# A change to a kernel

A Trainium2 kernel in raw Bass. Each change is traced through the code before it is run; then its result is given, and at the end why.

## The inputs

From the reference program:

~~~python
kernel_name = 'mk_decoder_postln_d2_seqx_r4_792e1f'
~~~

The reference program's inputs, by name, type and shape:

~~~text
x: float32 [8, 256, 256]
ctx_768: float32 [8, 256, 192]
L0_attn_W_qkv: float32 [256, 768]
L0_attn_b_qkv: float32 [768]
L0_attn_W_vconv: float32 [256, 3]
L0_xattn_Wv: float32 [128, 256]
L0_xattn_bv: float32 [128]
L0_xattn_Wt: float32 [128, 192]
L0_xattn_bt: float32 [128]
L0_ffn_w1_w: float32 [1024, 256]
L0_ffn_w1_s: float32 [1024]
L0_ffn_w2_w: float32 [1024, 256]
L0_ffn_w2_s: float32 [1024]
L0_ffn_h1_w: float32 [1024, 1024]
L0_ffn_h1_s: float32 [1024]
L0_ffn_h2_w: float32 [1024, 1024]
L0_ffn_h2_s: float32 [1024]
L0_ffn_w3_w: float32 [256, 1024]
L0_ffn_w3_s: float32 [256]
L1_attn_Wqkv: float32 [768, 256]
L1_attn_bqkv: float32 [768]
L1_attn_Wout: float32 [256, 256]
L1_attn_bout: float32 [256]
L1_attn_proj: float32 [16, 16, 64]
L1_xattn_Wq: float32 [256, 256]
L1_xattn_bq: float32 [256]
L1_xattn_Wk: float32 [192, 256]
L1_xattn_bk: float32 [256]
L1_xattn_Wv: float32 [192, 256]
L1_xattn_bv: float32 [256]
L1_xattn_Wo: float32 [256, 256]
L1_xattn_bo: float32 [256]
L1_ffn_gate_w: float32 [256, 8]
L1_ffn_w1: float32 [8, 256, 1024]
L1_ffn_b1: float32 [8, 1024]
L1_ffn_w2: float32 [8, 1024, 256]
L1_ffn_b2: float32 [8, 256]
~~~

## The kernel

This version passes the check below. Parts that the changes do not touch are left out, as marked.

~~~python
from contextlib import ExitStack
import numpy as np
import concourse.bass as bass
from concourse import mybir
F32 = mybir.dt.float32
F32R = mybir.dt.float32r
U32 = mybir.dt.uint32
ALU = mybir.AluOpType
ACT = mybir.ActivationFunctionType
AX = mybir.AxisListType
P = 128
B, S, D = 8, 256, 256
DC = 192
TT = S // P
NT = B * TT
KC = D // P
CK = DC // 2
HID = 1024
FC = HID // P
NH, DH, M = 16, 16, 64
NE = 8
SB = 512
NSB = B * S // SB
BPS = SB // S
# ... lines 25 to 27 left out
MASKED = -2.0 ** 126
CW = 1024
# ... lines 30 to 36 stand in the diff
NPIECE = 2 * KC + 2 * FC + 2
BR = BT // P
# ... lines 39 to 44 stand in the diff
class Line:
    def __init__(self, e, own):
        self.e, self.own, self.n, self.met = e, own, 0, {}
    def wait_ge(self, sem, value):
        if value > self.met.get(id(sem), 0):
            self.e.wait_ge(sem, value)
            self.met[id(sem)] = value
    def mark(self, made):
        made.then_inc(self.own, 1)
        self.n += 1
    def wait_own(self):
        self.wait_ge(self.own, self.n)
class Use:
    def __init__(self, bank, filled, full, drained, turn):
        self.ap, self.filled, self.full, self.drained, self.turn = bank, filled, full, drained, turn
        self.done = turn + 1
# ... lines 61 to 63 left out
        for step, r in enumerate(range(at) if isinstance(at, int) else at):
            order.append((first + r, prio if isinstance(prio, int) else prio[step], first, n, name, step, args))
    return [x[4:] for x in sorted(order)]
def ab_steps():
    items = [(0, 0, "X", (0,), 1), (5, 0, "RC", (), 1), (0, 0, "WQ", (), 1)]
# ... lines 69 to 74 left out
def de_steps():
    items = [(0, 5, "CN", (b,), 1) for b in range(B - BPS, B)]
    for b in range(B):
# ... lines 78 to 82 left out
        items += [(d + 5 + 4 * c, 5, "DDR", (b, c), 1) for c in range(KC)]
        items.append((d + 10, 5, "DFIN", (b,), 4))
# ... lines 85 to 91 stand in the diff
def g_steps():
    return in_rounds([(b, 0, "SUM", (b,), 3) for b in range(B)])
AB, DE, FS, GS = ab_steps(), de_steps(), f_steps(), g_steps()
def bank_order():
    every, low, held, upper, wide = range(8), range(6), range(6, 8), range(4, 8), range(8, 10)
# ... lines 97 to 99 left out
    for name, step, args in AB:
# ... lines 101 to 106 left out
    for name, step, args in DE:
# ... lines 108 to 117 left out
        elif name in ("DDR", "EDR"):
# ... lines 119 to 125 left out
        elif name == "PAIR" and args[1] % 2:
            out.append((("E", "a", args[0], args[1] // 2), upper))
# ... lines 128 to 135 stand in the diff
            out.append((("F", "h", j, q), low))
        elif step == 2 and q == 0:
            out.append((("F", "y", j), held))
    return out
def build(nc, a, out):
    ctx, mid, early, late = ExitStack(), ExitStack(), ExitStack(), ExitStack()
    first_pieces, dw_scope, part, fpart, cpart = (ExitStack() for _ in range(5))
    with ctx:
        def sem(name):
            return ctx.enter_context(nc.semaphore(name))
        def sb(name, shape, dt=F32, scope=ctx, side="left"):
            return scope.enter_context(nc.sbuf_tensor(name, shape, dt, side=side))
        def hilo(name, shape, scope, side="left"):
            return [sb(f"{name}_{n}", shape, F32R, scope, side) for n in ("hi", "lo")]
        def ring(n, make):
            return [make(i) for i in range(n)]
        psum = ctx.enter_context(nc.psum_tensor("bank", [P, 8 * 512], F32))
        banks = [psum[:, i * 512:(i + 1) * 512] for i in range(8)] + [psum[:, i * 1024:(i + 1) * 1024] for i in range(2)]
        filled, drained = [sem(f"filled{i}") for i in range(10)], [sem(f"drained{i}") for i in range(10)]
        fills, turns, nth, use, turns_before = [0] * 10, [0] * 10, {}, {}, {}
# ... lines 156 to 165 left out
        x_tok = sb("x_tok", [P, NT, D])
        ident = sb("ident", [P, P])
        ones = sb("ones", [P, P])
        minus_half = sb("minus_half", [P, 4])
# ... lines 170 to 172 left out
        before = sb("before", [P, P], F32R)
        ones_r = sb("ones_r", [P, P], F32R)
        seen = sb("seen", [P, NE], F32R)
        codes = sb("codes", [P, NT, TOPK], U32)
# ... lines 177 to 182 stand in the diff
                                             for n in ("var", "pow", "scale", "x", "xhi"))
# ... lines 184 to 187 left out
        ctx_t = ring(2, lambda i: hilo(f"ctx{i}", [CK, 2, S], mid))
# ... lines 189 to 194 stand in the diff
        def xt(b):
# ... lines 196 to 201 left out
        mask_a = sb("mask_a", [P, P], F32, early)
        bqkv = sb("bqkv", [P, 6], F32, early)
        wconv = sb("wconv", [P, KC, 3], F32, early)
        wraw = ring(3, lambda i: sb(f"wraw{i}", [P, CW], F32, first_pieces, "right"))
# ... lines 206 to 221 left out
        rn = ring(4, lambda i: sb(f"rn{i}", [P, 4], F32, early))
# ... lines 223 to 229 stand in the diff
        s_xdve, s_xpool, s_wqkv, s_bw, s_before = sem("xdve"), sem("xpool"), sem("wqkv"), sem("bw"), sem("before")
        s_const, s_rtmem, s_none, s_vz = sem("const"), sem("rtmem"), sem("none"), sem("vz")
        s_u, s_conv, s_nm, s_phi = sem("a_u"), sem("a_conv"), sem("a_nm"), sem("a_phi")
        s_ctx, s_rn, s_dg = sem("ctx"), sem("b_rn"), sem("b_dg")
        s_piece = sem("piece")
# ... lines 235 to 241 left out
        hf = ring(2, lambda i: sb(f"hf{i}", [P, SB], F32, late, "right"))
        sg = ring(2, lambda i: sb(f"sg{i}", [P, SB], F32, late, "right"))
# ... lines 244 to 246 left out
        first_pieces.close()
# ... lines 248 to 264 stand in the diff
        mask_d = sbp("mask_d", [P, 3 * P])
# ... lines 266 to 271 stand in the diff
        low_e = sbp("lowE", [P, 2 * TT])
        shift_e = ring(3, lambda i: sbp(f"shiftE{i}", [P, 2 * TT, S]))
        prob_e = [stage_room[:, i * 4 * S:(i + 1) * 4 * S].rearrange("p (i k s) -> p i k s", i=2, k=TT) for i in range(3)]
# ... lines 275 to 281 stand in the diff
        mid.close()
        scale_e = float(DH) ** -0.5
        lim = CLAMP / scale_e
        l_db, l_eb = sem("l_db"), sem("l_eb")
        s_dwo, s_ew = sem("dwo"), sem("ew")
        s_xb, s_cthi = {k: sem(f"xb_{k}") for k in "DE"}, {k: sem(f"ct_hi_{k}") for k in "DE"}
        s_vone, s_prob = sem("ones"), sem("e_prob")
# ... lines 289 to 308 stand in the diff
        ycs = [sb(f"yc{b}", [P, TOPK, TT, D], F32, cpart, "right") for b in range(B)]
        cpart.close()
        l_w1, l_w2 = ring(4, lambda i: sem(f"l_w1{i}")), ring(4, lambda i: sem(f"l_w2{i}"))
        l_xg, l_bc = ring(4, lambda i: sem(f"l_xg{i}")), sem("l_bc")
        w_y = ring(3, lambda i: sem(f"w_y{i}"))
        l_yc = ring(B, lambda i: sem(f"l_yc{i}"))
        s_frow, s_fw, s_codes, s_slots, s_tok = (sem(f"f_{n}") for n in ("row", "w", "codes", "slots", "tok"))
        s_xghi, s_w1hi, s_w2hi, s_w1lo, s_w2lo, s_w2lp = (sem(f"f_{n}") for n in ("xghi", "w1hi", "w2hi", "w1lo", "w2lo", "w2lp"))
        s_gh, s_y = sem("f_gh"), sem("f_y")
        w_out = sem("w_out")
# ... lines 319 to 325 left out
        def transposes(pe, parts):
            for dst, src in parts:
                n = src.shape[0]
                made = pe.e.transpose(dst, src, ident[0:n, 0:n])
            return made
# ... lines 331 to 345 left out
        def ln_pow(pool, fam, b):
            _, _, rstd = ln[fam][b % 2]
# ... lines 348 to 350 left out
        def ln_scale(dve, fam, b):
            _, mv, rstd = ln[fam][b % 2]
            dve.wait_ge(s_pow[fam], b + 1)
            dve.e.scalar_tensor_tensor(out=mv[:, :, 0], in0=mv[:, :, 0], scalar=-1.0, in1=rstd[:, :], op0=ALU.mult,
                                       op1=ALU.mult).then_inc(s_scale[fam], 1)
        def ln_apply(act, fam, k, r):
            _, mv, rstd = ln[fam][k % 2]
# ... lines 358 to 361 left out
                                        bias=mv[:, t, 0:1])
# ... lines 363 to 369 stand in the diff
        def ln_hi(act, fam, b, hi):
            u = use[fam, "x", b]
            act.wait_ge(u.filled, u.full)
            act.e.activation(hi, u.ap[:, :].rearrange("p (c t) -> p c t", c=KC), ACT.Identity).then_inc(s_xhi[fam], 1)
        def ln_lo(dve, fam, b, hi, lo):
            u = use[fam, "x", b]
            dve.wait_ge(s_xhi[fam], b + 1)
            dve.e.tensor_tensor(lo, u.ap[:, :].rearrange("p (c t) -> p c t", c=KC), f(hi), ALU.subtract).then_inc(u.drained, 1)
# ... lines 378 to 409 left out
        def add_seen(line, b):
            u = use["E", "r", b]
            line.wait_ge(u.filled, u.full)
            line.wait_ge(s_seen, b)
            line.wait_ge(s_rb, b + 1)
# ... lines 415 to 420 stand in the diff
            return w2raw[j % 4][:, q * PAIR * D:(q + 1) * PAIR * D].rearrange("p (k n) -> p k n", k=PAIR)
        def pool_program(pool):
            def split(pair, raw, done):
                pool.mark(pool.e.tensor_scalar(pair[0], raw, 1.0, 0.0, ALU.mult, ALU.add))
                pool.wait_own()
                pool.e.tensor_tensor(pair[1], raw, f(pair[0]), ALU.subtract).then_inc(done, 1)
# ... lines 427 to 442 left out
            for name, step, args in AB:
                if name == "X" and args[0] >= 2:
                    b, = args
                    pool.wait_ge(l_xt[b % 2], 16 * (b // 2 + 1))
                    split([x[:, :, b * S:(b + 1) * S] for x in (xt_hi, xt_lo)], xraw[b % 2][:, :, :], s_xpool)
                elif name == "RC":
# ... lines 449 to 454 stand in the diff
                    for i, (pair, src) in enumerate(((wv_b, "B_wv"), (wt_b, "B_wt"))):
                        pool.wait_ge(l_stage[1 - i], 16)
# ... lines 457 to 501 left out
            last = use["C", "y", B - 1]
# ... lines 503 to 508 left out
            for name, step, args in DE:
# ... lines 510 to 535 left out
                elif name == "EFIN":
# ... lines 537 to 541 left out
                        set_shares(pool, b)
# ... lines 543 to 550 stand in the diff
                                    slot_codes, bass.IndirectOffsetOnAxis(ap=slot[b % 2][:, t, j:j + 1], axis=0),
                                    codes[:, b * TT + t, j:j + 1], None).then_inc(w_codes[b % 2], 16)
            def gather(dst, rows, index, done):
# ... lines 554 to 595 stand in the diff
                        split_w(n + AHEAD)
                elif step == 3:
                    u = use["F", "y", j]
                    pool.wait_ge(s_slots, 1)
# ... lines 600 to 607 left out
        def sync_program(sp):
            def load(dst, src, done):
                sp.e.dma_start(dst, src).then_inc(done, 16)
# ... lines 611 to 614 left out
            for name, step, args in AB:
                if name == "X":
                    b, = args
                    if b >= 2:
                        sp.wait_ge(*((s_xdve, b - 1) if b < 4 else (s_xpool, b - 3)))
                    load(xraw[b % 2][:, :, :], a["xT"][:, :, b * S:(b + 1) * S], l_xt[b % 2])
                    if b == 0:
# ... lines 622 to 624 left out
                        load(wconv[:, :], a["A_wconv"], l_ab)
# ... lines 626 to 632 stand in the diff
                    sp.wait_ge(s_wqkv, 3)
# ... lines 634 to 637 left out
                elif name == "RC":
# ... lines 639 to 641 left out
                    load(block_no[:, :], a["block_no"], l_rt)
# ... lines 643 to 650 stand in the diff
                    load(ctx_raw[b % 2][:, :, :], a["ctxT"][:, :, b * S:(b + 1) * S], l_ctx[b % 2])
            wait_xt(sp, "B", B - 1)
# ... lines 653 to 661 left out
            last = use["C", "y", B - 1]
# ... lines 663 to 674 left out
            sp.wait_ge(s_ew, 1)
            load(staged(1, a["E_wk"]), a["E_wk"], l_stage[1])
            sp.wait_ge(s_dwo, 1)
# ... lines 678 to 683 stand in the diff
                for part, (src, done) in enumerate(((qk_hi, s_qkhi), (qk_lo, s_qklo))):
                    sp.wait_ge(done, n + 1)
# ... lines 686 to 689 left out
                sp.wait_ge(w_qk[which], 16 * 8 * (b + 1))
                if b >= 2:
                    old = use["E", "s", b - 2, PAIRS - 1]
                    sp.wait_ge(old.filled, old.full)
                load(f((q_e if which else k_e)[b % 2]).rearrange("p j s -> p (j s)"),
                     held.rearrange("i r (d j) s -> (i r d) (j s)", j=4), l_qk[b % 2])
            for name, step, args in DE:
                b = args[0]
                if name == "EPRE" and step == 0:
                    sp.wait_ge(s_ctx, B + b - 1)
# ... lines 700 to 708 stand in the diff
                for k in range(TOPK):
                    load(ycs[b][:, k, :, :], y_rows.rearrange("(k b t p) d -> k b p t d", k=TOPK, b=B, t=TT)[k, b], l_yc[b])
            for name, step, (b,) in GS:
                if step == 2:
# ... lines 713 to 719 stand in the diff
        def tensor_program(pe):
            for name, step, args in AB:
                if name == "A":
                    b, = args
                    ub = {k: use["A", k, b] for k in "qkvscupo"}
                    if step == 0:
                        wait_x(pe, b)
                        for n, k in enumerate("vqk"):
                            u = ub[k]
                            hi, lo = (third(w, k) for w in wqkv)
                            pe.wait_ge(s_wqkv, n + 1)
                            pe.wait_ge(u.drained, u.turn)
                            for c in range(KC):
                                col = slice(c * P, (c + 1) * P)
                                made = product(pe, u.ap[:, c * S:(c + 1) * S],
                                               [((hi[:, i, col], lo[:, i, col]), x) for i, x in enumerate(xt(b))])
# ... lines 736 to 743 stand in the diff
                        for j, (qt, kt) in enumerate(((0, 0), (1, 0), (1, 1))):
# ... lines 745 to 886 left out
            for name, step, args in DE:
# ... lines 888 to 977 left out
                elif name == "PAIR" and step == 0:
# ... lines 979 to 982 left out
                    for t in range(TT):
                        for i in range(2):
                            rows = slice(i * 4 * DH, (i + 1) * 4 * DH)
# ... lines 986 to 1041 left out
            for i in (8, 9):
                pe.wait_ge(drained[i], turns_before["F"][i])
            u = use["F", "n"]
# ... lines 1045 to 1057 stand in the diff
            block_x(0)
# ... lines 1059 to 1064 stand in the diff
                    u, ux = use["F", "h", j, q], use["F", "x", j]
                    pe.wait_ge(ux.drained, ux.done)
                    pe.wait_ge(s_w1lo, n + 1)
                    pe.wait_ge(u.drained, u.turn)
# ... lines 1069 to 1090 left out
        def scalar_program(act):
            act.wait_ge(s_const, 1)
            act.e.activation(small_a[0][:, 8:12], minus_half[:, :], ACT.Exp)
            for name, step, args in AB:
# ... lines 1095 to 1144 left out
                elif name == "B":
                    b, = args
# ... lines 1147 to 1153 stand in the diff
                            act.wait_ge(old.filled, old.full)
# ... lines 1155 to 1158 left out
                            act.wait_ge(old.filled, old.full)
                        for i, (ps, bias) in enumerate(halves):
# ... lines 1161 to 1167 stand in the diff
                            act.wait_ge(old.filled, old.full)
# ... lines 1169 to 1219 left out
            for name, step, args in DE:
# ... lines 1221 to 1287 left out
                elif name == "EFIN":
# ... lines 1289 to 1297 left out
                    elif step == 5:
                        r = rt[b % 2]
                        act.wait_ge(s_rm, b + 1)
                        for t in range(TT):
# ... lines 1302 to 1307 stand in the diff
                if n >= 4:
                    old = use["F", "h", *divmod(n - 4, NQ)]
                    act.wait_ge(old.filled, old.full)
                act.e.activation(w1[n % 4][0][:, :, :], w1_cols(j, q), ACT.Identity).then_inc(s_w1hi, 1)
                act.wait_ge(l_w2[j % 4], 16 * (j // 4 + 1))
                act.wait_ge(s_y, n - 5)
                act.e.activation(w2[n % 6][0][:, :, :], w2_cols(j, q), ACT.Identity).then_inc(s_w2hi, 1)
            def block_x(j):
                u = use["F", "x", j]
                act.wait_ge(u.filled, u.full)
                if j >= 2:
                    old = use["F", "h", j - 2, NQ - 1]
                    act.wait_ge(old.filled, old.full)
                act.e.activation(xgt[j % 2][0][:, :, :], u.ap[:, :].rearrange("p (c t) -> p c t", c=KC), ACT.Identity).then_inc(s_xghi, 1)
# ... lines 1322 to 1342 left out
        def vector_program(dve):
            def x_split(b):
                raw = xraw[b % 2]
                hi, lo = (x[:, :, b * S:(b + 1) * S] for x in (xt_hi, xt_lo))
# ... lines 1347 to 1354 left out
            for name, step, args in AB:
# ... lines 1356 to 1364 left out
                elif name == "A":
# ... lines 1366 to 1382 left out
                    elif step == 1:
# ... lines 1384 to 1387 left out
                        dve.wait_own()
# ... lines 1389 to 1395 stand in the diff
                            dve.wait_ge(old.filled, old.full)
                        dve.e.scalar_tensor_tensor(out=ndiag_a[b % 2][:, :, :], in0=u.ap[:, :].rearrange("p (t k) -> p t k", t=TT)[:, :, 0:P],
                                                   scalar=-1.0, in1=ident[:, None, :].to_broadcast([P, TT, P]), op0=ALU.mult,
                                                   op1=ALU.mult).then_inc(u.drained, 1)
# ... lines 1400 to 1440 left out
            def into_hidden(s, part, o, done):
                hi, lo = hid[part % 2]
# ... lines 1443 to 1517 left out
            def finish(stage, step, b):
                if step == 0:
                    u = use[stage, "c", b]
                    dve.wait_ge(s_cthi[stage], b + 1)
                    hi, lo = cT2[stage]
# ... lines 1523 to 1536 left out
            for name, step, args in DE:
# ... lines 1538 to 1582 left out
                elif name == "EFIN":
# ... lines 1584 to 1596 left out
                    elif step == 6:
# ... lines 1598 to 1606 left out
                        dve.mark(made)
# ... lines 1608 to 1613 stand in the diff
                        dve.wait_own()
# ... lines 1615 to 1622 left out
                    elif step == 7:
# ... lines 1624 to 1633 left out
                        dve.mark(dve.e.tensor_reduce(rank[:, :, 0:TOPK], ohr, AX.X, ALU.add))
# ... lines 1635 to 1646 stand in the diff
            for i in range(1, NE):
# ... lines 1648 to 1659 left out
            dve.mark(dve.e.scalar_tensor_tensor(out=row_stats[:, 2:3], in0=row_stats[:, 0:1], scalar=float(XPB), in1=row_no[:, :],
                                                op0=ALU.mult, op1=ALU.add))
# ... lines 1662 to 1705 stand in the diff
                        block_x(j + 1)
# ... lines 1707 to 1712 left out
                    dve.e.tensor_tensor(lo[:, :, :], src, f(hi[:, :, :]), ALU.subtract).then_inc(s_gh, 1)
                elif step == 2 and q == NQ - 1:
                    u = use["F", "y", j]
                    dve.wait_ge(s_y, n + 1)
                    dve.wait_ge(w_y[j % 3], 16 * BR * (j // 3))
                    dve.e.tensor_tensor(ysb[j % 3][:, :, :], u.ap[:, :].rearrange("p (t d) -> p t d", t=BR),
                                        w2raw[j % 4][:, None, FC * D:W2C].to_broadcast([P, BR, D]), ALU.add).then_inc(u.drained, 1)
            for name, step, (b,) in GS:
                if step == 0:
                    dve.wait_ge(l_yc[b], 32)
                    dve.wait_ge(s_x["E"], b + 1)
                    dve.wait_ge(s_sh, B)
                    for k in range(TOPK):
                        dve.wait_own()
# ... lines 1727 to 1736 left out
        def _(e):
            tensor_program(Line(e, own["pe"]))
        @block.scalar
        def _(e):
            scalar_program(Line(e, own["act"]))
        @block.vector
        def _(e):
            vector_program(Line(e, own["dve"]))
        @block.gpsimd
        def _(e):
            pool_program(Line(e, own["pool"]))
        @block.sync
        def _(e):
            sync_program(Line(e, None))
def kernel(**inputs):
# ... lines 1752 to 1754 left out
    def rows(w, n=P):
# ... lines 1756 to 1814 left out
    aps = {k: nc.dram_tensor(f"in_{k}", arrays[f"in_{k}"].shape, mybir.dt.from_np(arrays[f"in_{k}"].dtype),
                             kind="ExternalInput").ap() for k in laid}
# ... lines 1817 to 1820 left out
~~~

## The check

Each version is built for the chip and then run in the instruction-level simulator with its race detector on. The run must end, and the outputs must be finite and agree with the reference within bounds. A version can fail by a data race, a semaphore race, a deadlock, NaN or inf, wrong values, a read of memory that it has not written, or a refusal by the build. The simulator fills memory that was never written with NaN and refuses most reads of bytes that still belong to an earlier tile. The race detector takes semaphore waits and drains, with what follows from them, as order. Queue order serves between TensorE's matmuls and transposes, except in the row-tile case below; on another engine it does not order a compute instruction's write after an earlier compute instruction's read, whatever the distance. It also counts as data races, when nothing orders them, two engines on one PSUM bank and 32-partition quadrant, reads included; two matmuls from different row tiles of one tiling mode into one bank and quadrant; and two Pool instructions in which different Q7 cores both read or both write the same 16 partitions, the cores being counted from each operand's start partition. A wait on an engine's compute instruction covers its earlier compute instructions. Most reads of SBUF or PSUM bytes last written under another tensor's name are refused, padding included.

## Change 1, to the kernel above

~~~diff
--- before.py
+++ after.py
@@ -30,7 +30,8 @@
 TOPK = 2
 BT = 256
 XPB = B * S // BT
-NBK = (TOPK * B * S - NE) // BT + NE
+NMORE = (TOPK * B * S - NE) // BT
+NBK = NE + NMORE
 NONE = 1 << 20
 PAIRS = NH // 2
 QUADS = NH // 4
@@ -39,6 +40,7 @@
 PAIR = 2
 NQ = FC // PAIR
 AHEAD = 2
+CODES_AT = (1, 0)
 W1C, W2C = KC * HID + FC, FC * D + D
 def f(ap):
     return ap.bitcast(F32)
@@ -85,7 +87,7 @@
         items.append((e - 6, 5, "EPRE", (b,), (0, 1, 2, 7)))
         items += [(e + p, (0, 1, 2), "PAIR", (b, p), (0, 2, 4)) for p in range(PAIRS)]
         items += [(e + 8 + 4 * c, 5, "EDR", (b, c), 1) for c in range(KC)]
-        items.append((e + 13, 5, "EFIN", (b,), (0, 1, 2, 4, 4, 5, 7, 8)))
+        items.append((e + 13, 5, "EFIN", (b,), (0, 1, 2, 4, 4, 5, 7, 8, 9)))
     return in_rounds(items)
 def f_steps():
     return in_rounds([(NQ * j + q, 0, "BLK", (j, q), 4 if q == NQ - 1 else 3) for j in range(NBK) for q in range(NQ)])
@@ -128,8 +130,10 @@
         elif name in ("DFIN", "EFIN"):
             key = {0: "c", 1: "o", 3: "x", 5: "l", 7: "r"}.get(step)
             out += [((name[0], key, *args), upper)] if key else []
-    out += [(("F", "n"), low), (("F", "i"), low), (("F", "x", 0), low)]
+    out += [(("F", "n"), low), (("F", "x", 0), low)]
     for name, step, (j, q) in FS:
+        if (step, j, q) == (0, *CODES_AT):
+            out.append((("F", "i"), low))
         if step == 0 and q == NQ - 2 and j + 1 < NBK:
             out.append((("F", "x", j + 1), low))
         if step == 0:
@@ -177,6 +181,8 @@
         block_no = sb("block_no", [P, NBK])
         row_no = sb("row_no", [P, 1])
         none_t = sb("none", [P, (NE * B * S + BT) // P], U32)
+        zeros = sb("zeros", [P, D])
+        slot = ring(2, lambda i: sb(f"slot{i}", [P, TT, TOPK], U32))
         ln = {k: [(sb(f"ln{k}_stats{i}", [P, TT, 6]), sb(f"ln{k}_mv{i}", [P, TT, 2]), sb(f"ln{k}_rstd{i}", [P, TT]))
                   for i in range(2)] for k in "ABCDE"}
         s_var, s_pow, s_scale, s_x, s_xhi = ({k: sem(f"ln{k}_{n}") for k in "ABCDE" if n != "xhi" or k != "E"}
@@ -189,6 +195,7 @@
         stage_room = sb("staging", [P, 2 * KC * 3 * D], F32, mid)
         staging = [stage_room[:, i * KC * 3 * D:(i + 1) * KC * 3 * D] for i in range(2)]
         x_rows = nc.dram_tensor("x_rows", (B * S, D), F32, kind="Internal").ap()
+        x_slots = nc.dram_tensor("x_slots", (NE * B * S, D), F32, kind="Internal").ap()
         y_rows = nc.dram_tensor("y_rows", (TOPK * B * S, D), F32, kind="Internal").ap()
         split_qk = ring(2, lambda i: nc.dram_tensor(f"split_qk{i}", (2, 2, 4, 4 * DH, KC * S), F32, kind="Internal").ap())
         slot_codes = nc.dram_tensor("slot_codes", (NE * B * S + BT, 1), U32, kind="Internal").ap()
@@ -223,7 +230,7 @@
         dgt = ring(2, lambda i: sb(f"dgt{i}", [P, TT, P], F32, early))
         rec = ring(2, lambda i: sb(f"recB{i}", [P, TT, S], F32, early))
         early.close()
-        l_ident, l_ab, l_mask, l_wqkv = sem("l_ident"), sem("l_ab"), sem("l_mask"), ring(3, lambda i: sem(f"l_wqkv{i}"))
+        l_ident, l_ab, l_wqkv = sem("l_ident"), sem("l_ab"), ring(3, lambda i: sem(f"l_wqkv{i}"))
         l_xt, l_x, l_stage = ring(2, lambda i: sem(f"l_xt{i}")), ring(2, lambda i: sem(f"l_x{i}")), ring(2, lambda i: sem(f"l_stage{i}"))
         l_ctx, l_piece = ring(2, lambda i: sem(f"l_ctx{i}")), ring(3, lambda i: sem(f"l_piece{i}"))
         l_rt, w_empty = sem("l_rt"), sem("w_empty")
@@ -248,17 +255,7 @@
         l_ffn, s_hid, s_dw = sem("l_ffn"), sem("hid"), sem("dw")
         sbp = lambda name, shape, dt=F32: sb(name, shape, dt, part, "right")
         xd = [sbp(f"xd_{n}", [P, KC, S], F32R) for n in ("hi", "lo")]
-        xe = [sbp(f"xe_{n}", [P, KC, S], F32R) for n in ("hi", "lo")]
         v_d = sbp("v_d", [P, TT, NH, 32])
-        v_e = ring(2, lambda i: sbp(f"v_e{i}", [P, TT, NH, 32]))
-        acc = {k: sbp(f"acc_{k}", [P, 2, S]) for k in "DE"}
-        rin2 = {k: sbp(f"rin_{k}", [P, NH]) for k in "DE"}
-        ctok2 = {k: sbp(f"ctxtok_{k}", [P, TT, D]) for k in "DE"}
-        cT2 = {k: [sbp(f"ctxT_{k}_{n}", [P, KC, S], F32R) for n in ("hi", "lo")] for k in "DE"}
-        eq, ek = hilo("eq", [P, KC, D], part, "right"), hilo("ek", [CK, 2, D], part, "right")
-        ev, eo = hilo("ev", [CK, 2, D], part, "right"), hilo("eo", [P, KC, D], part, "right")
-        ebq, ebk = sbp("ebq", [P, KC]), sbp("ebk", [P, KC])
-        ebv, ebo = sbp("ebv", [P, D]), sbp("ebo", [P, D])
         dwo = [sbp(f"dwo_{n}", [P, KC, D], F32R) for n in ("hi", "lo")]
         proj = sbp("proj", [P, PAIRS, P])
         dbias, dbv, dbo = sbp("dbias", [P, 2 * KC]), sbp("dbv", [P, D]), sbp("dbo", [P, D])
@@ -266,6 +263,16 @@
         qk_d = sbp("qkD", [P, KC, 2, S])
         feat = ring(2, lambda i: sbp(f"feat{i}", [P, 2, 2, S]))
         aw = ring(4, lambda i: sbp(f"aw{i}", [P, 2, 3 * P]))
+        acc, ctok2, cT2, rin2 = {}, {}, {}, {}
+        for k in "DE":
+            acc[k], ctok2[k], rin2[k] = sbp(f"acc_{k}", [P, 2, S]), sbp(f"ctxtok_{k}", [P, TT, D]), sbp(f"rin_{k}", [P, NH])
+            cT2[k] = [sbp(f"ctxT_{k}_{n}", [P, KC, S], F32R) for n in ("hi", "lo")]
+        xe = [sbp(f"xe_{n}", [P, KC, S], F32R) for n in ("hi", "lo")]
+        v_e = ring(2, lambda i: sbp(f"v_e{i}", [P, TT, NH, 32]))
+        eq, ek = hilo("eq", [P, KC, D], part, "right"), hilo("ek", [CK, 2, D], part, "right")
+        ev, eo = hilo("ev", [CK, 2, D], part, "right"), hilo("eo", [P, KC, D], part, "right")
+        ebq, ebk = sbp("ebq", [P, KC]), sbp("ebk", [P, KC])
+        ebv, ebo = sbp("ebv", [P, D]), sbp("ebo", [P, D])
         qk_raw, qk_hi, qk_lo = sbp("qk_raw", [P, KC, S]), sbp("qk_hi", [P, KC, S], F32R), sbp("qk_lo", [P, KC, S], F32R)
         q_e, k_e = ([x[:, i, :].rearrange("p (j s) -> p j s", j=PAIRS) for i in range(2)] for x in (xt_hi, xt_lo))
         top_e = ring(2, lambda i: sbp(f"topE{i}", [P, 2 * TT]))
@@ -275,7 +282,6 @@
         xtf = sbp("xtf", [P, KC, S])
         rt = ring(2, lambda i: sbp(f"route{i}", [P, TT, 13, NE]))
         ridx = ring(2, lambda i: sbp(f"ridx{i}", [P, TT, NE], U32))
-        slot = ring(2, lambda i: sbp(f"slot{i}", [P, TT, TOPK], U32))
         both = ring(2, lambda i: sbp(f"both{i}", [P, TT, NE], F32R))
         part.close()
         dw_scope.close()
@@ -289,20 +295,26 @@
         s_qkhi, s_qklo, w_qk, l_qk = sem("e_qkhi"), sem("e_qklo"), ring(2, lambda i: sem(f"w_qk{i}")), ring(2, lambda i: sem(f"l_qk{i}"))
         s_rm, s_re, s_rf, s_rb, s_rs, s_sh = (sem(f"r_{n}") for n in ("m", "e", "f", "b", "s", "sh"))
         s_seen, s_slot = sem("r_seen"), sem("r_slot")
+        w_slots = sem("w_slots")
         w_rows, w_codes = ring(2, lambda i: sem(f"w_rows{i}")), ring(2, lambda i: sem(f"w_codes{i}"))
         sbf = lambda name, shape, dt=F32: sb(name, shape, dt, fpart, "right")
-        w1raw, w2raw = ring(4, lambda i: sbf(f"w1raw{i}", [P, W1C])), ring(4, lambda i: sbf(f"w2raw{i}", [P, W2C]))
-        w1 = ring(4, lambda i: hilo(f"w1{i}", [P, KC, PAIR * P], fpart, "right"))
-        w2 = ring(6, lambda i: hilo(f"w2{i}", [P, PAIR, D], fpart, "right"))
+        w1raw, w2raw, w1, w2 = [], [], [], []
+        for i in range(6):
+            if i < 4:
+                w1raw.append(sbf(f"w1raw{i}", [P, W1C]))
+                w2raw.append(sbf(f"w2raw{i}", [P, W2C]))
+                w1.append(hilo(f"w1{i}", [P, KC, PAIR * P], fpart, "right"))
+            w2.append(hilo(f"w2{i}", [P, PAIR, D], fpart, "right"))
         xg = ring(4, lambda i: sbf(f"xg{i}", [P, BR, D]))
         xgt = ring(2, lambda i: hilo(f"xgT{i}", [P, KC, BT], fpart, "right"))
         gf = ring(2, lambda i: sbf(f"gf{i}", [P, PAIR * BT]))
         gh = ring(4, lambda i: hilo(f"gh{i}", [P, PAIR, BT], fpart, "right"))
         ysb = ring(3, lambda i: sbf(f"yblock{i}", [P, BR, D]))
         counts, ends, past = sbf("counts", [P, NE]), sbf("ends", [P, NE]), sbf("past", [P, NE])
-        expert_of, row_stats, row_i = sbf("expert_of", [P, NBK]), sbf("row_stats", [P, 4]), sbf("row_i", [P, 1], U32)
-        wrow_i = sbf("wrow_i", [P, NBK], U32)
-        block_codes, block_codes_f = sbf("block_codes", [NBK, BT], U32), sbf("block_codes_f", [NBK, BT])
+        expert_of, row_stats, row_i = sbf("expert_of", [P, NMORE]), sbf("row_stats", [P, 4]), sbf("row_i", [P, 1], U32)
+        wrow_i = sbf("wrow_i", [P, NMORE], U32)
+        block_codes = [sbf("first_codes", [NE, BT], U32), sbf("more_codes", [NMORE, BT], U32)]
+        block_codes_f = [sbf("first_codes_f", [NE, BT]), sbf("more_codes_f", [NMORE, BT])]
         code_f, token_f = sbf("code_f", [P, BR * NBK]), sbf("token_f", [P, BR * NBK])
         slot_i, token_i = sbf("slot_i", [P, BR * NBK], U32), sbf("token_i", [P, BR * NBK], U32)
         fpart.close()
@@ -363,7 +375,7 @@
             made.then_inc(s_x[fam], 1)
         def ln_pe(pe, fam, b):
             u = use[fam, "x", b]
-            pe.wait_ge(l_ident, 32)
+            pe.wait_ge(l_ident, 48)
             pe.wait_ge(s_x[fam], b + 1)
             pe.wait_ge(u.drained, u.turn)
             transposes(pe, quarters(u.ap, x_tok[:, b * TT:(b + 1) * TT, :])).then_inc(u.filled, 1)
@@ -415,6 +427,10 @@
             line.mark(line.e.tensor_tensor(seen[:, :], f(seen[:, :]), f(both[b % 2][:, 0, :]), ALU.add))
             line.wait_own()
             line.e.tensor_tensor(seen[:, :], f(seen[:, :]), f(both[b % 2][:, 1, :]), ALU.add).then_inc(s_seen, 1)
+        def first_rows(i):
+            return x_slots[i * B * S:i * B * S + BT, :].rearrange("(t p) d -> p t d", p=P)
+        def x_landed(line, j):
+            line.wait_ge(l_xg[j % 4], 16 * (j // 4 + 1) if j < NE else 16 * (NE // 4 + BR * ((j - NE) // 4 + 1)))
         def w1_cols(j, q):
             return w1raw[j % 4][:, 0:KC * HID].rearrange("p (k n) -> p k n", k=KC)[:, :, q * PAIR * P:(q + 1) * PAIR * P]
         def w2_cols(j, q):
@@ -449,6 +465,7 @@
                     pool.e.memset(f(ones_r[:, :]), 1.0).then_inc(s_rtmem, 1)
                     pool.e.memset(f(seen[:, :]), 0.0).then_inc(s_rtmem, 1)
                     pool.e.memset(none_t[:, :], NONE).then_inc(s_none, 1)
+                    pool.e.memset(zeros[:, :], 0.0).then_inc(s_none, 1)
                 elif name == "P0":
                     piece(0)
                 elif name == "WB":
@@ -543,8 +560,15 @@
                     elif step == 7:
                         if b < B - 1:
                             add_seen(pool, b)
-                        pool.wait_ge(w_empty, 16)
+                        pool.wait_ge(w_empty, 16 * (1 + NE))
                         pool.wait_ge(s_slot, b + 1)
+                        pool.wait_ge(s_x["E"], b + 1)
+                        for t in range(TT):
+                            for j in range(TOPK):
+                                pool.e.indirect_dma_start(
+                                    x_slots, bass.IndirectOffsetOnAxis(ap=slot[b % 2][:, t, j:j + 1], axis=0),
+                                    x_tok[:, b * TT + t, :], None).then_inc(w_slots, 16)
+                    elif step == 8:
                         for t in range(TT):
                             for j in range(TOPK):
                                 pool.e.indirect_dma_start(
@@ -554,42 +578,35 @@
                 pool.e.indirect_dma_start(dst, None, rows, bass.IndirectOffsetOnAxis(ap=index, axis=0)).then_inc(done, 16)
             def gather_weights(j):
                 pool.wait_ge(s_fw, 1)
-                if j >= 4:
-                    old = use["F", "h", j - 4, NQ - 1]
-                    pool.wait_ge(old.drained, old.done)
-                gather(w1raw[j % 4][:, :], a["F_w1"], wrow_i[:, j:j + 1], l_w1[j % 4])
-                if j >= 4:
-                    old = use["F", "y", j - 4]
-                    pool.wait_ge(old.drained, old.done)
-                gather(w2raw[j % 4][:, :], a["F_w2"], wrow_i[:, j:j + 1], l_w2[j % 4])
+                old = use["F", "h", j - 4, NQ - 1]
+                pool.wait_ge(old.drained, old.done)
+                gather(w1raw[j % 4][:, :], a["F_w1"], wrow_i[:, j - NE:j - NE + 1], l_w1[j % 4])
+                old = use["F", "y", j - 4]
+                pool.wait_ge(old.drained, old.done)
+                gather(w2raw[j % 4][:, :], a["F_w2"], wrow_i[:, j - NE:j - NE + 1], l_w2[j % 4])
             def gather_x(j):
                 pool.wait_ge(s_tok, 1)
                 for i in range(2):
                     pool.wait_ge(w_rows[i], 16 * B // 2)
-                if j >= 4:
-                    old = use["F", "x", j - 4]
-                    pool.wait_ge(old.filled, old.full)
+                old = use["F", "x", j - 4]
+                pool.wait_ge(old.filled, old.full)
                 for t in range(BR):
                     gather(xg[j % 4][:, t, :], x_rows, token_i[:, t * NBK + j:t * NBK + j + 1], l_xg[j % 4])
             def split_w(n):
                 pool.wait_ge(s_w2hi, n + 1)
                 pool.e.tensor_tensor(w2[n % 6][1][:, 1, :], w2_cols(*divmod(n, NQ))[:, 1, :], f(w2[n % 6][0][:, 1, :]),
                                      ALU.subtract).then_inc(s_w2lp, 1)
-            pool.wait_ge(s_frow, 1)
-            for i in range(2):
-                pool.wait_ge(w_codes[i], 16 * 4 * (B // 2))
-            gather(block_codes[:, :], slot_codes.rearrange("(r s) one -> r (s one)", s=BT), row_i[0:NBK, 0:1], l_bc)
-            gather_weights(0)
-            gather_x(0)
-            for j in (1, 2):
-                gather_weights(j)
-                gather_x(j)
             for n in range(AHEAD):
                 split_w(n)
             for name, step, (j, q) in FS:
                 n = j * NQ + q
                 if step == 0:
-                    if q == 2 and j + 3 < NBK:
+                    if (j, q) == (0, 1):
+                        pool.wait_ge(s_frow, 1)
+                        for i in range(2):
+                            pool.wait_ge(w_codes[i], 16 * 4 * (B // 2))
+                        gather(block_codes[1][:, :], slot_codes.rearrange("(r s) one -> r (s one)", s=BT), row_i[0:NMORE, 0:1], l_bc)
+                    if q == 2 and NE <= j + 3 < NBK:
                         gather_weights(j + 3)
                         gather_x(j + 3)
                     if n + AHEAD < NBK * NQ:
@@ -626,7 +643,7 @@
                         load(ident[:, :], a["ident"], l_ident)
                     load(x_tok[:, b * TT:(b + 1) * TT, :], a["x"][:, b * TT:(b + 1) * TT, :], l_x[b % 2])
                 elif name == "WQ":
-                    load(mask_a[:, :], a["mask_a"], l_mask)
+                    load(mask_a[:, :], a["mask_a"], l_ident)
                     load(b_bias[:, :], a["B_b"], l_ident)
                 elif name == "WB":
                     load(staged(1, a["B_wv"]), a["B_wv"], l_stage[1])
@@ -643,8 +660,10 @@
                     load(row_no[:, :], a["row_no"], l_rt)
                     sp.wait_ge(s_bw, 1)
                     load(staging[1][:, 0:P], a["before"], l_stage[1])
-                    sp.wait_ge(s_none, 1)
+                    sp.wait_ge(s_none, 2)
                     load(slot_codes.rearrange("(p n) one -> p (n one)", p=P), none_t[:, :], w_empty)
+                    for i in range(NE):
+                        load(first_rows(i), zeros[:, None, :].to_broadcast([P, BR, D]), w_empty)
                 elif name == "B" and step == 0:
                     b, = args
                     sp.wait_ge(s_ctx, b - 1)
@@ -678,6 +697,21 @@
             load(staged(0, a["E_wv"]), a["E_wv"], l_stage[0])
             sp.wait_ge(s_ew, 2)
             load(staged(1, a["E_wo"]), a["E_wo"], l_stage[1])
+            def first_weights(j):
+                rows = slice(j * P, (j + 1) * P)
+                if j >= 4:
+                    old = use["F", "h", j - 4, NQ - 1]
+                    sp.wait_ge(old.drained, old.done)
+                load(w1raw[j % 4][:, :], a["F_w1"][rows], l_w1[j % 4])
+                if j >= 4:
+                    old = use["F", "y", j - 4]
+                    sp.wait_ge(old.drained, old.done)
+                load(w2raw[j % 4][:, :], a["F_w2"][rows], l_w2[j % 4])
+            def first_x(j):
+                if j >= 4:
+                    old = use["F", "x", j - 4]
+                    sp.wait_ge(old.filled, old.full)
+                load(xg[j % 4][:, :, :], first_rows(j), l_xg[j % 4])
             def stack_heads(b, which):
                 n, held = 2 * b + which, split_qk[b % 2][which]
                 sp.wait_ge(l_qk[b % 2], 16 * 2 * (b // 2))
@@ -700,9 +734,24 @@
                     load(ctx_raw[b % 2][:, :, :], a["ctxT"][:, :, b * S:(b + 1) * S], l_ctx[b % 2])
                 elif name == "EPRE" and step < 3:
                     stack_heads(b, step - 1)
+                    if (b, step) == (B - 1, 2):
+                        last = use["D", "o", b]
+                        sp.wait_ge(last.drained, last.done)
+                        for j in range(2):
+                            first_weights(j)
                 elif name == "EFIN" and step == 4:
                     sp.wait_ge(s_x["E"], b + 1)
                     load(x_rows[b * S:(b + 1) * S, :].rearrange("(t p) d -> p t d", p=P), x_tok[:, b * TT:(b + 1) * TT, :], w_rows[b % 2])
+            sp.wait_ge(s_slot, B)
+            sp.wait_ge(w_slots, 16 * 4 * B)
+            first_x(0)
+            first_x(1)
+            for j in range(2, NE):
+                first_weights(j)
+                first_x(j)
+            for i in range(2):
+                sp.wait_ge(w_codes[i], 16 * 4 * (B // 2))
+            load(block_codes[0][:, :], slot_codes[0:NE * B * S].rearrange("(e s) one -> e (s one)", e=NE)[:, 0:BT], l_bc)
             for i in range(3):
                 sp.wait_ge(w_y[i], 16 * BR * len(range(i, NBK, 3)))
             for b in range(B):
@@ -713,7 +762,8 @@
                     sp.wait_ge(s_x["C"], B + b + 1)
                     load(out[b * TT:(b + 1) * TT].rearrange("t p d -> p t d"), x_tok[:, b * TT:(b + 1) * TT, :], w_out)
             sp.wait_ge(w_out, 16 * B)
-            sp.wait_ge(w_empty, 16)
+            sp.wait_ge(w_empty, 16 * (1 + NE))
+            sp.wait_ge(w_slots, 16 * 4 * B)
             for i in range(2):
                 sp.wait_ge(w_rows[i], 16 * B // 2)
                 sp.wait_ge(w_codes[i], 16 * 4 * (B // 2))
@@ -736,8 +786,7 @@
                             made.then_inc(u.filled, 1)
                     elif step == 1:
                         u = ub["s"]
-                        pe.wait_ge(l_ident, 32)
-                        pe.wait_ge(l_mask, 16)
+                        pe.wait_ge(l_ident, 48)
                         pe.wait_ge(ub["q"].drained, ub["q"].done)
                         pe.wait_ge(ub["k"].drained, ub["k"].done)
                         pe.wait_ge(u.drained, u.turn)
@@ -1045,13 +1094,9 @@
             pe.wait_ge(s_seen, B)
             pe.wait_ge(u.drained, u.turn)
             pe.e.matmul(u.ap[:, 0:NE], ones_r[:, :], seen[:, :], start=True, stop=True).then_inc(u.filled, 1)
-            u = use["F", "i"]
-            pe.wait_ge(s_codes, 1)
-            pe.wait_ge(u.drained, u.turn)
-            transposes(pe, [(u.ap[:, t * NBK:(t + 1) * NBK], block_codes_f[:, t * P:(t + 1) * P]) for t in range(BR)]).then_inc(u.filled, 1)
             def block_x(j):
                 u = use["F", "x", j]
-                pe.wait_ge(l_xg[j % 4], 16 * BR * (j // 4 + 1))
+                x_landed(pe, j)
                 pe.wait_ge(u.drained, u.turn)
                 transposes(pe, [(u.ap[:, c * BT + t * P:c * BT + (t + 1) * P], xg[j % 4][:, t, c * P:(c + 1) * P])
                                 for c in range(KC) for t in range(BR)]).then_inc(u.filled, 1)
@@ -1059,6 +1104,12 @@
             for name, step, (j, q) in FS:
                 n = j * NQ + q
                 if step == 0:
+                    if (j, q) == CODES_AT:
+                        u = use["F", "i"]
+                        pe.wait_ge(s_codes, 2)
+                        pe.wait_ge(u.drained, u.turn)
+                        transposes(pe, [(u.ap[:, t * NBK + k * NE:t * NBK + (NBK if k else NE)], block_codes_f[k][:, t * P:(t + 1) * P])
+                                        for t in range(BR) for k in range(2)]).then_inc(u.filled, 1)
                     if q == NQ - 2 and j + 1 < NBK:
                         block_x(j + 1)
                     (h1, l1), (xh, xl) = w1[n % 4], xgt[j % 2]
@@ -1147,7 +1198,7 @@
                     u = use["B", "v", b]
                     if step == 1:
                         halves = [(u.ap[:, i * S:(i + 1) * S], b_bias[:, i:i + 1]) for i in range(2)]
-                        act.wait_ge(l_ident, 32)
+                        act.wait_ge(l_ident, 48)
                         act.wait_ge(u.filled, u.full)
                         if b >= 2:
                             old = use["B", "n", b - 2]
@@ -1161,7 +1212,7 @@
                             made = act.e.activation(vt[b % 4][:, i, :], ps, ACT.Identity, bias=bias)
                         made.then_inc(u.drained, 1)
                     elif step == 3:
-                        act.wait_ge(l_ident, 32)
+                        act.wait_ge(l_ident, 48)
                         act.wait_ge(s_rn, b + 1)
                         if b >= 2:
                             old = use["B", "r", b - 2]
@@ -1302,6 +1353,8 @@
                             made = act.e.activation(r[:, t, 1, :], r[:, t, 0, :], ACT.Exp, bias=r[:, t, 5, 0:1],
                                                     accum_out=r[:, t, 5, 1:2])
                         made.then_inc(s_re, 1)
+                        if b == B - 1:
+                            act.e.activation(top_e[0][:, :], minus_half[:, :], ACT.Gelu)
             def split_w(n):
                 j, q = divmod(n, NQ)
                 act.wait_ge(l_w1[j % 4], 16 * (j // 4 + 1))
@@ -1389,7 +1442,7 @@
                         dve.e.tensor_scalar(nmx, mx, -scale_a, None, ALU.mult).then_inc(s_nm, 1)
                     elif step == 2:
                         u = ub["p"]
-                        dve.wait_ge(l_ident, 32)
+                        dve.wait_ge(l_ident, 48)
                         dve.wait_ge(s_phi, b + 1)
                         if b >= 2:
                             old = use["A", "o", b - 2]
@@ -1608,6 +1661,7 @@
                         dve.wait_own()
                         if b >= 2:
                             dve.wait_ge(w_codes[b % 2], 16 * 4 * (b // 2))
+                            dve.wait_ge(w_slots, 16 * 4 * b)
                         for t in range(TT):
                             made = dve.e.max_index(ix[:, t, :], top[:, t, :], ex[:, t, :])
                         dve.mark(made)
@@ -1635,12 +1689,40 @@
                         dve.wait_own()
                         dve.e.scalar_tensor_tensor(out=slot[b % 2][:, :, :], in0=idf[:, :, 0:TOPK], scalar=float(B * S),
                                                    in1=rank[:, :, 0:TOPK], op0=ALU.mult, op1=ALU.add).then_inc(s_slot, 1)
+            def split_w(n):
+                j, q = divmod(n, NQ)
+                dve.wait_ge(s_w1hi, n + 1)
+                dve.e.tensor_tensor(w1[n % 4][1][:, :, :], w1_cols(j, q), f(w1[n % 4][0][:, :, :]), ALU.subtract).then_inc(s_w1lo, 1)
+                dve.wait_ge(s_w2hi, n + 1)
+                dve.e.tensor_tensor(w2[n % 6][1][:, 0, :], w2_cols(j, q)[:, 0, :], f(w2[n % 6][0][:, 0, :]),
+                                    ALU.subtract).then_inc(s_w2lo, 1)
+            def block_x(j):
+                u = use["F", "x", j]
+                dve.wait_ge(s_xghi, j + 1)
+                dve.e.tensor_tensor(xgt[j % 2][1][:, :, :], u.ap[:, :].rearrange("p (c t) -> p c t", c=KC), f(xgt[j % 2][0][:, :, :]),
+                                    ALU.subtract).then_inc(u.drained, 1)
+            def row_codes():
+                dve.wait_ge(l_bc, 32)
+                for k in range(2):
+                    dve.e.tensor_copy(block_codes_f[k][:, :], block_codes[k][:, :]).then_inc(s_codes, 1)
+                u = use["F", "i"]
+                dve.wait_ge(u.filled, u.full)
+                dve.e.tensor_copy(code_f[:, :], u.ap[:, 0:BR * NBK]).then_inc(u.drained, 1)
+                dve.wait_ge(u.drained, u.done)
+                dve.e.tensor_copy(slot_i[:, :], code_f[:, :]).then_inc(s_slots, 1)
+                dve.mark(dve.e.tensor_scalar(token_f[:, :], code_f[:, :], float(B * S), float(-B * S), ALU.is_ge, ALU.mult))
+                dve.wait_own()
+                dve.mark(dve.e.tensor_tensor(token_f[:, :], token_f[:, :], code_f[:, :], ALU.add))
+                dve.wait_own()
+                dve.e.tensor_scalar(token_i[:, :], token_f[:, :], float(B * S - 1), None, ALU.min).then_inc(s_tok, 1)
+            for n in range(AHEAD):
+                split_w(n)
             u = use["F", "n"]
             dve.wait_ge(u.filled, u.full)
             dve.e.tensor_copy(counts[:, :], u.ap[:, 0:NE]).then_inc(u.drained, 1)
             dve.wait_ge(u.drained, u.done)
-            dve.mark(dve.e.tensor_scalar(ends[:, :], counts[:, :], 0.0, None, ALU.is_gt))
-            for i in range(1, XPB):
+            dve.mark(dve.e.tensor_scalar(ends[:, :], counts[:, :], float(BT), None, ALU.is_gt))
+            for i in range(2, XPB):
                 dve.wait_own()
                 dve.mark(dve.e.scalar_tensor_tensor(out=ends[:, :], in0=counts[:, :], scalar=float(i * BT), in1=ends[:, :],
                                                     op0=ALU.is_gt, op1=ALU.add))
@@ -1662,44 +1744,20 @@
             dve.wait_own()
             dve.mark(dve.e.tensor_tensor(row_stats[:, 2:3], row_stats[:, 2:3], row_stats[:, 1:2], ALU.subtract))
             dve.wait_own()
-            dve.e.tensor_scalar(row_i[:, :], row_stats[:, 2:3], float(NE * XPB), None, ALU.min).then_inc(s_frow, 1)
-            dve.mark(dve.e.tensor_scalar(expert_of[:, :], block_no[:, :], ends[:, 0:1], None, ALU.is_ge))
+            dve.e.tensor_scalar(row_i[:, :], row_stats[:, 2:3], 1.0, float(NE * XPB), ALU.add, ALU.min).then_inc(s_frow, 1)
+            dve.mark(dve.e.tensor_scalar(expert_of[:, :], block_no[:, 0:NMORE], ends[:, 0:1], None, ALU.is_ge))
             for i in range(1, NE - 1):
                 dve.wait_own()
-                dve.mark(dve.e.scalar_tensor_tensor(out=expert_of[:, :], in0=block_no[:, :], scalar=ends[:, i:i + 1],
+                dve.mark(dve.e.scalar_tensor_tensor(out=expert_of[:, :], in0=block_no[:, 0:NMORE], scalar=ends[:, i:i + 1],
                                                     in1=expert_of[:, :], op0=ALU.is_ge, op1=ALU.add))
             dve.wait_own()
             dve.e.tensor_scalar(wrow_i[:, :], expert_of[:, :], float(P), row_no[:, 0:1], ALU.mult, ALU.add).then_inc(s_fw, 1)
-            dve.wait_ge(l_bc, 16)
-            dve.e.tensor_copy(block_codes_f[:, :], block_codes[:, :]).then_inc(s_codes, 1)
-            u = use["F", "i"]
-            dve.wait_ge(u.filled, u.full)
-            dve.e.tensor_copy(code_f[:, :], u.ap[:, 0:BR * NBK]).then_inc(u.drained, 1)
-            dve.wait_ge(u.drained, u.done)
-            dve.e.tensor_copy(slot_i[:, :], code_f[:, :]).then_inc(s_slots, 1)
-            dve.mark(dve.e.tensor_scalar(token_f[:, :], code_f[:, :], float(B * S), float(-B * S), ALU.is_ge, ALU.mult))
-            dve.wait_own()
-            dve.mark(dve.e.tensor_tensor(token_f[:, :], token_f[:, :], code_f[:, :], ALU.add))
-            dve.wait_own()
-            dve.e.tensor_scalar(token_i[:, :], token_f[:, :], float(B * S - 1), None, ALU.min).then_inc(s_tok, 1)
-            def split_w(n):
-                j, q = divmod(n, NQ)
-                dve.wait_ge(s_w1hi, n + 1)
-                dve.e.tensor_tensor(w1[n % 4][1][:, :, :], w1_cols(j, q), f(w1[n % 4][0][:, :, :]), ALU.subtract).then_inc(s_w1lo, 1)
-                dve.wait_ge(s_w2hi, n + 1)
-                dve.e.tensor_tensor(w2[n % 6][1][:, 0, :], w2_cols(j, q)[:, 0, :], f(w2[n % 6][0][:, 0, :]),
-                                    ALU.subtract).then_inc(s_w2lo, 1)
-            def block_x(j):
-                u = use["F", "x", j]
-                dve.wait_ge(s_xghi, j + 1)
-                dve.e.tensor_tensor(xgt[j % 2][1][:, :, :], u.ap[:, :].rearrange("p (c t) -> p c t", c=KC), f(xgt[j % 2][0][:, :, :]),
-                                    ALU.subtract).then_inc(u.drained, 1)
-            for n in range(AHEAD):
-                split_w(n)
             block_x(0)
             for name, step, (j, q) in FS:
                 n = j * NQ + q
                 if step == 0:
+                    if (j, q) == CODES_AT:
+                        row_codes()
                     if n + AHEAD < NBK * NQ:
                         split_w(n + AHEAD)
                     if q == NQ - 2 and j + 1 < NBK:
~~~

### Trace

1. Hunks in order.
- `NMORE` = (4096-8)//256 = 15; `NBK` = 23 as before. `CODES_AT = (1, 0)`.
- EFIN gets a ninth step (8). In the bank order, `("F","i")` moves to BLK (1,0).
- `zeros` [128,256] is new; `slot` moves to the left side. DRAM `x_slots` is added.
- `l_mask` is folded into `l_ident`, with waits now at 48.
- The `part` and `fpart` layouts are reordered. `block_codes` and `block_codes_f` become pairs, [8,256] and [15,256]. `w_slots` is new.
- `first_rows` and `x_landed` are added.
- Pool: memset of `zeros`, scatters of x rows at step 7, codes at step 8; its gathers cover only j >= 8, and the code gather sits at (0,1).
- Sync: zero fills, `first_weights`, `first_x`, and the load of `block_codes[0]` on `l_bc`.
- Tensor: code transposes at (1,0). Scalar: an early Gelu. Vector: `row_codes` at (1,0), and the extra-block count starts at `BT`.

2. `l_ident`. The three loads are ident, `mask_a` and `b_bias`, 16 each. Every printed wait is 48, the full total, so no subset of the three can satisfy it. Closed.

3. Are the zero fills ordered before the scatters? `s_none` gets two increments and sync waits for 2. `w_empty` then gets 1 + 8 DMAs, and Pool waits `16 * (1 + NE)` = 144 before any scatter. The scatter of x also waits `s_x["E"]` and `s_slot`. Rows of `first_rows(i)` with no token read zeros, written under that name. Sync reads after `w_slots` = 16*4*8 = 512, the full count. Closed by those waits.

4. Can `slot[b % 2]` be rewritten under a scatter? For b = 2 the vector engine waits `w_slots` 128, which is all of batches 0 and 1. Batch 2's scatters need `s_slot` 3, which comes later, so no other increment can fill that count. The wait is stricter than needed, but batch b-1's step 7 belongs to an earlier EFIN series. Nothing printed makes it circular.

5. Do the early weights hit live bytes? `first_weights(0)` and `(1)` are issued in EPRE of b = 7, after D's "o" drained. The `fpart` bytes are: `w1raw0` 8224, `w2raw0` 9216, `w1` 4096, `w2` 4096 = 25632. With raw pair 1 that is 25632 + 17440 = 43072. The D-only part runs xd 4096, v_d 4096, dwo 4096, proj 4096, biases 2064, mask_d 1536, qk_d 4096, feat 8192, aw 12288 = 44560, plus whatever is on the one omitted line. If both scopes start at one base, the raw buffers end inside D's dead bytes. The base relative to `dw_scope` is left out; if the new stack starts lower, it only moves away from E's buffers.

6. Semaphore totals. `l_xg[0]`: j = 0 gives 16 and j = 4 gives 32. j = 8 adds two gathers, 64, and `x_landed` gives 16*(2 + 2*1) = 64. The last block, j = 22, is on slot 2: 16*(2 + 2*4) = 160, against loads 2 and 6 (32) and gathers 10, 14, 18, 22 (128). It matches. `l_w1[0]` at j = 8 wants 48, with 32 from sync and 16 from the gather; that gather waits for h(4,3) drained, so it follows load 4.

7. Block arithmetic. `ends` counts `counts > i*256` for i = 1 to 7, the extra blocks per expert, and their sum is at most 15. The row is XPB*expert + offset + 1, capped at 64, the NONE row. The transposes write columns t*23+0..7 and t*23+8..22, with `ident[0:8,0:8]` and `ident[0:15,0:15]`. All fit.

8. Who supplies `l_bc` = 32? `row_codes` has `dve.wait_ge(l_bc, 32)`. One 16 is Pool's gather at (0,1) and the other is sync's `load(block_codes[0][:, :], ..., l_bc)`. No other printed line increments `l_bc`. Pool's part: it needs `s_frow`, which the vector engine raises before `block_x(0)`, and `w_codes`, complete after EFIN. It arrives.

9. Sync's part. After `first_x(1)` comes `for j in range(2, NE): first_weights(j); first_x(j)`, and only then the load of `block_codes[0]`. So j = 2..7 must all be issued first. Does any of them wait on work that comes after `row_codes`?
- j = 2, 3: no waits.
- j = 4: `use["F","h",0,3]` drained, then `use["F","y",0]` drained, then `use["F","x",0]` filled.
- j = 5: `use["F","h",1,3]` drained and `use["F","y",1]` drained.

10. Rounds. BLK (j,q) starts at round 4j+q and step r is one round later each. (1,0) step 0 is round 4; (0,3) step 0 is round 3, step 1 round 4, step 2 round 5. h(0,3) is filled at round 3, and its step 1 sorts before (1,0) in round 4 because its `first` is smaller (3 against 4). So j = 4's w1 wait can pass and `w1raw[0]` is loaded.

11. y(0) is drained by the vector add under `elif step == 2 and q == NQ - 1`, so at (0,3) step 2, round 5. The vector stream meets (1,0) step 0 at round 4, where `if (j, q) == CODES_AT: row_codes()` blocks on `l_bc` 32. The add for y(0) is behind that wait on the same engine, and its instruction stream does not pass a waiting instruction. Sync waits inside `first_weights(4)` for y(0) drained before it can reach the `l_bc` load. This closes the cycle: vector waits for `l_bc`, sync's `l_bc` load waits for y(0) drained, and y(0) drained waits for vector.

12. Could the bank turn counts make y(0)'s wait pass early? `drained` is compared with `turn + 1` for that use, and `("F","y",0)` is on a held bank. Only its own drain brings the count there. A second, independent cycle backs this up: the tensor engine at (1,0) waits `s_codes` 2, which also comes after `l_bc` 32, so h(1,3) is never filled and `first_weights(5)` would block too. Pool does not break it; at round 6 it waits `s_slots`, also from `row_codes`.

13. Remaining places. The early Gelu reads `minus_half` [P,4] and writes `top_e[0]` [P,4], shapes equal, after `s_rm` of the last batch. `zeros` adds 1024 bytes on the left and the split code buffers add 2048 in `fpart`; the space total cannot be formed from the printed lines.

14. Weighing. No race was found before the FFN stage. The cycle of steps 9 to 11 does not depend on timing or data: `l_bc` stays at 16, with vector, tensor, sync and then Pool stopped. The forecast is a deadlock in block 1 of the FFN, before any y row reaches the final sum.

Verdict before the run: it deadlocks (chance of passing: 4 in 100).

### Result

The version deadlocked.

~~~text
DeadlockException: Deadlock detected!
simulate(): machine quiescent with 23 timeline(s) still parked — deadlock:
  core 0 I-11180: parked on SemWait { wait: SyncWait { sync_type: semaphore, id: 102, ant_name: Some("filled2"), wait_mode: sem_ge_imm, wait_value: Some(33), wait_reg: None }, receive_overhead_ns: 4 }
  core 0 I-14417: parked on SemWait { wait: SyncWait { sync_type: semaphore, id: 227, ant_name: Some("l_bc"), wait_mode: sem_ge_imm, wait_value: Some(32), wait_reg: None }, receive_overhead_ns: 7 }
  core 0 I-16681: parked on SemWait { wait: SyncWait { sync_type: semaphore, id: 246, ant_name: Some("f_w2hi"), wait_mode: sem_ge_imm, wait_value: Some(8), wait_reg: None }, receive_overhead_ns: 35 }
[cut]
~~~

## Trying a fix

Steps 9 to 11 found it: the `l_bc` wait for 32 in the message is `row_codes`, while sync sits at y(0) before its code load. The waits for `filled2` 33 and `f_w2hi` 8 are likely followers; the rest is cut. The load must precede j = 4.

~~~diff
--- before.py
+++ after.py
@@ -748,9 +748,10 @@
             first_x(1)
             for j in range(2, NE):
+                if j == 4:
+                    for i in range(2):
+                        sp.wait_ge(w_codes[i], 16 * 4 * (B // 2))
+                    load(block_codes[0][:, :], slot_codes[0:NE * B * S].rearrange("(e s) one -> e (s one)", e=NE)[:, 0:BT], l_bc)
                 first_weights(j)
                 first_x(j)
-            for i in range(2):
-                sp.wait_ge(w_codes[i], 16 * 4 * (B // 2))
-            load(block_codes[0][:, :], slot_codes[0:NE * B * S].rearrange("(e s) one -> e (s one)", e=NE)[:, 0:BT], l_bc)
             for i in range(3):
                 sp.wait_ge(w_y[i], 16 * BR * len(range(i, NBK, 3)))
~~~

Blocks 2 and 3 need no drained FFN use, so sync reaches the code load once Pool's last code scatters land, and those precede Pool's FFN steps. `l_bc` then gets both increments, and `row_codes` no longer depends on y(0). All counts and the space total stay the same. The remaining risk is a hidden fault in later blocks, in the extra-block gathers or in the reordered bytes, which the first run never reached. Chance of passing: 85 in 100.

The patched version stopped with an error in the simulator.

~~~text
RuntimeError: Attempt to update semaphore #227 l_bc in software dma but it must start at 0 and instead its value is 16
~~~

### A second try, on top of the first

The deadlock's stated cause is not refuted: sync's code load now lands, and a hidden second fault shows. The message's 16 on `l_bc` is that load's increment; the software DMA is Pool's `gather(block_codes[1]...)`, first to use `l_bc` from that queue, which needs 0. The change's sync load on `l_bc` set it off. The same slip sits in `first_weights` and `first_x`: `l_w1`, `l_w2` and `l_xg` stand at 32 before Pool's gathers of j = 8. Sync's loads need other semaphores. From `f_w2hi` 246, `w_out` counts to 252 of 256, so thirteen new ones do not fit. `l_yc[j]`, used by sync only at the end, can take expert j's three loads, and `w_empty`, at 144, the code load.

~~~diff
--- before.py
+++ after.py
@@ -430,6 +430,9 @@
         def first_rows(i):
             return x_slots[i * B * S:i * B * S + BT, :].rearrange("(t p) d -> p t d", p=P)
-        def x_landed(line, j):
-            line.wait_ge(l_xg[j % 4], 16 * (j // 4 + 1) if j < NE else 16 * (NE // 4 + BR * ((j - NE) // 4 + 1)))
+        def landed(line, gathered, j, parts):
+            if j < NE:
+                line.wait_ge(l_yc[j], 16 * 3)
+            else:
+                line.wait_ge(gathered[j % 4], 16 * parts * ((j - NE) // 4 + 1))
         def w1_cols(j, q):
             return w1raw[j % 4][:, 0:KC * HID].rearrange("p (k n) -> p k n", k=KC)[:, :, q * PAIR * P:(q + 1) * PAIR * P]
@@ -703,14 +706,14 @@
                     old = use["F", "h", j - 4, NQ - 1]
                     sp.wait_ge(old.drained, old.done)
-                load(w1raw[j % 4][:, :], a["F_w1"][rows], l_w1[j % 4])
+                load(w1raw[j % 4][:, :], a["F_w1"][rows], l_yc[j])
                 if j >= 4:
                     old = use["F", "y", j - 4]
                     sp.wait_ge(old.drained, old.done)
-                load(w2raw[j % 4][:, :], a["F_w2"][rows], l_w2[j % 4])
+                load(w2raw[j % 4][:, :], a["F_w2"][rows], l_yc[j])
             def first_x(j):
                 if j >= 4:
                     old = use["F", "x", j - 4]
                     sp.wait_ge(old.filled, old.full)
-                load(xg[j % 4][:, :, :], first_rows(j), l_xg[j % 4])
+                load(xg[j % 4][:, :, :], first_rows(j), l_yc[j])
             def stack_heads(b, which):
                 n, held = 2 * b + which, split_qk[b % 2][which]
@@ -751,5 +754,5 @@
                     for i in range(2):
                         sp.wait_ge(w_codes[i], 16 * 4 * (B // 2))
-                    load(block_codes[0][:, :], slot_codes[0:NE * B * S].rearrange("(e s) one -> e (s one)", e=NE)[:, 0:BT], l_bc)
+                    load(block_codes[0][:, :], slot_codes[0:NE * B * S].rearrange("(e s) one -> e (s one)", e=NE)[:, 0:BT], w_empty)
                 first_weights(j)
                 first_x(j)
@@ -764,5 +767,5 @@
                     load(out[b * TT:(b + 1) * TT].rearrange("t p d -> p t d"), x_tok[:, b * TT:(b + 1) * TT, :], w_out)
             sp.wait_ge(w_out, 16 * B)
-            sp.wait_ge(w_empty, 16 * (1 + NE))
+            sp.wait_ge(w_empty, 16 * (2 + NE))
             sp.wait_ge(w_slots, 16 * 4 * B)
             for i in range(2):
@@ -1098,5 +1101,5 @@
             def block_x(j):
                 u = use["F", "x", j]
-                x_landed(pe, j)
+                landed(pe, l_xg, j, BR)
                 pe.wait_ge(u.drained, u.turn)
                 transposes(pe, [(u.ap[:, c * BT + t * P:c * BT + (t + 1) * P], xg[j % 4][:, t, c * P:(c + 1) * P])
@@ -1359,10 +1362,10 @@
             def split_w(n):
                 j, q = divmod(n, NQ)
-                act.wait_ge(l_w1[j % 4], 16 * (j // 4 + 1))
+                landed(act, l_w1, j, 1)
                 if n >= 4:
                     old = use["F", "h", *divmod(n - 4, NQ)]
                     act.wait_ge(old.filled, old.full)
                 act.e.activation(w1[n % 4][0][:, :, :], w1_cols(j, q), ACT.Identity).then_inc(s_w1hi, 1)
-                act.wait_ge(l_w2[j % 4], 16 * (j // 4 + 1))
+                landed(act, l_w2, j, 1)
                 act.wait_ge(s_y, n - 5)
                 act.e.activation(w2[n % 6][0][:, :, :], w2_cols(j, q), ACT.Identity).then_inc(s_w2hi, 1)
@@ -1704,5 +1707,6 @@
                                     ALU.subtract).then_inc(u.drained, 1)
             def row_codes():
-                dve.wait_ge(l_bc, 32)
+                dve.wait_ge(l_bc, 16)
+                dve.wait_ge(w_empty, 16 * (2 + NE))
                 for k in range(2):
                     dve.e.tensor_copy(block_codes_f[k][:, :], block_codes[k][:, :]).then_inc(s_codes, 1)
@@ -1779,5 +1783,5 @@
             for name, step, (b,) in GS:
                 if step == 0:
-                    dve.wait_ge(l_yc[b], 32)
+                    dve.wait_ge(l_yc[b], 16 * 5)
                     dve.wait_ge(s_x["E"], b + 1)
                     dve.wait_ge(s_sh, B)
~~~

Every Pool gather now meets a semaphore still at 0. Each first expert waits for 48, the full total of its three loads; the final pair follows all `w_y` waits and ends at 80. `w_empty` reaches 160 after Pool's waits for 144, through `w_codes`. The weights of j < 8 now also wait for their x rows, which adds no cycle. Left-out uses of `l_yc`, or a later hidden fault, are the main risk. Chance of passing: 80 in 100.

The patched version passed the check.

The run confirms the code load's new place and the separate semaphores together. The first try's move was run alone only up to the refusal, no hunk of the second try was tested alone, and the patched version was not run on a chip. The patch cures both faults. It gives up an overlap: the scalar engine's weight copies of j < 8 now also wait for the x rows.

"Every Pool gather now meets a semaphore still at 0" is false: only the first on each does; at j = 12 `l_w1[0]` stands at 16.

The first try's "`l_bc` then gets both increments" did not hold, as Pool's update was refused. The second try's "The change's sync load on `l_bc` set it off" holds only for the place that the first try gave that load. In change 1 the load stood behind the wait for y(0) drained, which itself needs `l_bc` at 32, so Pool's gather came first and met 0.

## Why change 1 failed

The first rule comes from the code: each engine runs its waits in program order, so a load cannot be issued past an earlier wait in its own stream. Before the change Pool issued the code gather ahead of every weight gather, and no FFN drain stood in front of it.

A chip would hang too, since no timing supplies the missing 16; the Trainium skill's page on debugging hangs lists unsatisfiable semaphore waits as a cause. No chip run is shown (not run).

The second rule is the simulator's: a semaphore has to be at 0 when a software DMA first updates it. The Trainium skill's page on DMA has a rule for DMA semaphores: one dedicated semaphore, at 0 at its first DMA use. Before the change `l_w1`, `l_w2`, `l_xg` and `l_bc` took increments from Pool's gathers alone, so each began there at 0. The change let sync's loads raise `l_w1`, `l_w2` and `l_xg` first, and the first try did so for `l_bc`. Only the refusal on `l_bc` was seen in a run; for the other three it is inferred from the same rule. Right totals do not help, because the refusal comes at the update and not at the wait.

The trace in hindsight. The forecast of a deadlock was right, and steps 9 to 11 decided it.

Step 6 missed a second fault. It adds sync's loads and Pool's gathers on `l_xg` and on `l_w1` and finds the totals right, but does not ask whether the semaphore is at 0 when Pool's software DMA first updates it. Step 8 does not ask it of `l_bc` either, but there Pool's gather came first in change 1. The run after the first try stopped on `l_bc`, before it could reach the gathers of j = 8; the patched version passes with the two kinds apart.

Step 5, "the one omitted line": no line is missing between the printed `dbias` and `qk_d` lines, as `mask_d` fills the gap; its 44560 and 43072 recount correctly.

Step 12, "at round 6 it waits `s_slots`": Pool calls `split_w(n + AHEAD)` at (1,1), round 5, and waits there for `s_w2hi` 8, so it likely stops before `s_slots`.

Step 10's claim that the w1 wait can pass rests on the left-out drain of h(0,3). Step 13 left the space total open; the build got past it.

To carry over. When a load moves to another engine's stream, or within one, list every wait issued before it there, and check that none needs work that comes, directly or through other engines, only after a wait for that load. Check too that its semaphore is not one that a software DMA first updates later and needs at 0.
